# A change to a kernel

A Trainium2 kernel in raw Bass. Each change is traced through the code before it is run; then its result is given, and at the end why.

## The inputs

From the reference program:

~~~python
kernel_name = 'mk_gps_d2_gnn_r16_1be55d'
~~~

The reference program's inputs, by name, type and shape:

~~~text
x: float32 [625, 768]
src: int32 [10000]
dst: int32 [10000]
edge_type_8: int32 [10000]
L0_gnn_W1: float32 [8, 768, 768]
L0_gnn_root1: float32 [768, 768]
L0_gnn_b1: float32 [768]
L0_gnn_W2: float32 [8, 768, 768]
L0_gnn_root2: float32 [768, 768]
L0_gnn_b2: float32 [768]
L0_mix_W_qkv: float32 [768, 2304]
L0_mix_b_qkv: float32 [2304]
L0_mix_W_proj: float32 [768, 768]
L0_mix_b_proj: float32 [768]
L0_mix_random_features: float32 [256, 64]
L0_ffn_Wg: float32 [768, 8]
L0_ffn_bg: float32 [8]
L0_ffn_W1: float32 [8, 768, 192]
L0_ffn_b1: float32 [8, 192]
L0_ffn_W2: float32 [8, 192, 384]
L0_ffn_b2: float32 [8, 384]
L0_ffn_W3: float32 [8, 384, 768]
L0_ffn_b3: float32 [8, 768]
L1_gnn_W1: float32 [768, 1024]
L1_gnn_a_src1: float32 [4, 256]
L1_gnn_a_dst1: float32 [4, 256]
L1_gnn_b1: float32 [1024]
L1_gnn_g1: float32 [1024]
L1_gnn_be1: float32 [1024]
L1_gnn_Wr1: float32 [768, 1024]
L1_gnn_br1: float32 [1024]
L1_gnn_W2: float32 [1024, 768]
L1_gnn_a_src2: float32 [1, 768]
L1_gnn_a_dst2: float32 [1, 768]
L1_gnn_b2: float32 [768]
L1_gnn_g2: float32 [768]
L1_gnn_be2: float32 [768]
L1_gnn_Wr2: float32 [1024, 768]
L1_gnn_br2: float32 [768]
L1_mix_w_qkv: float32 [768, 2304]
L1_mix_w_proj: float32 [768, 768]
L1_mix_ln_in_g: float32 [768]
L1_mix_ln_in_b: float32 [768]
L1_mix_ln_out_g: float32 [768]
L1_mix_ln_out_b: float32 [768]
L1_ffn_router_w: float32 [768, 8]
L1_ffn_router_b: float32 [8]
L1_ffn_w1: float32 [8, 768, 1152]
L1_ffn_b1: float32 [8, 1152]
L1_ffn_w2: float32 [8, 1152, 768]
L1_ffn_b2: float32 [8, 768]
~~~

## The kernel

This version passes the check below. Parts that the changes do not touch are left out, as marked.

~~~python
from contextlib import ExitStack
import concourse.bass as bass
from concourse import mybir
F32 = mybir.dt.float32
F32R = mybir.dt.float32r
I32 = mybir.dt.int32
I16 = mybir.dt.int16
U16 = mybir.dt.uint16
U32 = mybir.dt.uint32
BF16 = mybir.dt.bfloat16
ALU = mybir.AluOpType
ACT = mybir.ActivationFunctionType
AX = mybir.AxisListType
ds = bass.ds
P = 128
NODES = 625
TILES = 5
FULL = TILES - 1
LAST = NODES - FULL * P
COLS = TILES * P
HALF = COLS // 2
EDGES = 10000
EDGE_ROWS = 125
EDGE_COLS = EDGES // EDGE_ROWS
RELS = 8
DIM = 768
KD = DIM // P
# ... lines 28 to 31 left out
GROUPS = RELS * TILES
SLOT = 2 * P
HOTS = 4
SLOTS = -(-((EDGES + GROUPS * (SLOT - 1)) // SLOT) // HOTS) * HOTS
SUBS = 2 * SLOTS
HEADS0, HEAD0 = 12, 64
PAIRS = HEADS0 // 2
# ... lines 39 to 50 left out
CHOSEN = 2
MORE = NODES * CHOSEN // (SLOT_ROWS + 1)
XSLOTS = EXPERTS + MORE
CHOICES = TILES * CHOSEN
RING = 4
GHEADS, GCOL = 4, 256
# ... lines 57 to 60 left out
NO_EDGE = -1e30
class Unit:
    def __init__(self, first, i=0, per=0):
        self.n = first + per * i
        self.slot = first % 2
        self.loads = 16 * (first // 2 + 1) + 8 * per * i
class Order:
    def __init__(self, eng, sem):
        self.eng, self.sem, self.before, self.n = eng, sem, 0, 0
    def step(self, ins):
        ins.then_inc(self.sem, 1)
        self.n += 1
    def wait(self):
        self.eng.wait_ge(self.sem, self.before + self.n)
    def enter(self, i, per):
        self.start, self.per = self.before + self.n, per
        self.before, self.n = self.start + per * i, 0
    def leave(self, times):
        assert self.n == self.per, (self.n, self.per)
        self.before, self.n = self.start + self.per * times, 0
def build(nc, a, out):
    with ExitStack() as ctx:
        def dram(name, shape, dt):
            return nc.dram_tensor(name, shape, dt, kind="Internal").ap()
        def sem(name):
            return ctx.enter_context(nc.semaphore(name))
        def sems(name, n):
            return [sem(f"{name}{k}") for k in range(n)]
        def allocator(stack):
            def one(name, shape, dt):
                return stack.enter_context(nc.sbuf_tensor(name, shape, dt))
            def pair(name, shape):
                return one(name + "_hi", shape, F32R), one(name + "_lo", shape, F32R)
            return one, pair
# ... lines 95 to 97 left out
        count_dram = dram("counts", (P, TILES * COLS), U16)
        adj_dram = dram("adjacency", (RELS, P, TILES * COLS), U16)
        keep, keep2 = allocator(ctx)
        X = keep("x_rows", [P, TILES, DIM], F32)
        XT = keep2("xt", [P, KD, COLS])
        raw = [keep(f"weight_raw{s}", [P, UNIT], F32) for s in range(2)]
        W = [keep2(f"weight{s}", [P, UNIT]) for s in range(2)]
        ident = keep("ident", [P, P], F32)
# ... lines 106 to 108 left out
        stats = keep("stats", [P, TILES, 2, 6], F32)
        mv = keep("mean_var", [P, TILES, 2], F32)
        std = keep("std", [P, TILES], F32)
        rstd = keep("rstd", [P, TILES], F32)
        bias_rows = keep("bias_rows", [P, 2, DIM], F32)
        bias_row = [bias_rows[:, s, :] for s in range(2)]
        ps = ctx.enter_context(nc.psum_tensor("banks", [P, 8, BANK], F32))
        early = ExitStack()
        er, er2 = allocator(early)
        XN = er("xn_rows", [P, TILES, DIM], F32)
# ... lines 119 to 130 left out
        with ExitStack() as here:
            srt, _ = allocator(here)
# ... lines 133 to 159 left out
        with ExitStack() as here:
            mx, mx2 = allocator(here)
            attnT = mx2("attnT", [P, KD, COLS])
            qT = mx2("qT", [P, COLS])
            kT = mx2("kT", [P, COLS])
            v_f = [mx(f"v_f{s}", [P, WCOL], F32) for s in range(2)]
            phi_k = mx2("phi_k", [P, TILES, FEATS])
            phi_qT = mx2("phi_qT", [P, 2, COLS])
            kv = mx2("kv", [P, 2, 2, P])
# ... lines 169 to 181 stand in the diff
            A_r = [rg(f"a_rel{s}", [P, TILES, COLS], F32R) for s in range(2)]
            xn = rg2("xn", [P, TILES, DIM])
# ... lines 184 to 191 stand in the diff
        XN1 = wide[:, :, 0:DIM]
        count = lt("count", [P, TILES, COLS], U16)
        absent = lt("absent", [P, TILES, COLS], BF16)
        with ExitStack() as here:
            ma, _ = allocator(here)
            Q, K, V = [ma(n, [P, TILES, DIM], F32) for n in ("q_rows", "k_rows", "v_rows")]
# ... lines 198 to 203 stand in the diff
        g_e = [lt(f"att_logit{s}", [P, COLS], F32) for s in range(2)]
        g_p = [lt(f"att_p{s}", [P, COLS], F32) for s in range(2)]
        g_max = lt("att_max", [P, 2], F32)
        g_neg = lt("att_neg", [P, 2], F32)
# ... lines 208 to 227 left out
        with ExitStack() as here:
# ... lines 229 to 247 left out
            gate = fe("gate", [P, TILES, CHOSEN], F32)
# ... lines 249 to 265 left out
            place = fe("place", [P, CHOICES], I32)
# ... lines 267 to 292 left out
        ln_var = sem("ln_var")
        ln_std = sem("ln_std")
        rows_ready = sem("rows_ready")
# ... lines 296 to 317 left out
        slot_done = sem("slot_done")
        adj_out = sem("adj_out")
        rows_hi = sem("rows_hi")
        rows_lo = sem("rows_lo")
        a_in = [sems(f"a_in{layer}_", 2) for layer in range(2)]
        a_ready = sem("a_ready")
        cnt_full, cnt_used = sem("cnt_full"), sem("cnt_used")
        agg_full, agg_val, agg_hi, agg_done = sem("agg_full"), sem("agg_val"), sem("agg_hi"), sem("agg_done")
# ... lines 326 to 343 left out
        slot_ready = [sems(f"slot_ready{n}_", 2) for n in range(2)]
        t_full = sems("t_full", 2)
        t_hi = sems("t_hi", 2)
        t_lo = sems("t_lo", 2)
        eraw_ready = [sems(f"eraw_ready{n}_", RING) for n in range(2)]
        e_hi = sems("e_hi", 2)
        e_lo = sems("e_lo", 2)
        e_used = sems("e_used", 2)
        h_full = sems("h_full", 2)
        h_act = sems("h_act", 2)
        h_lo = sems("h_lo", 2)
# ... lines 355 to 365 stand in the diff
        xl_full = sem("xl_full")
        xl_hi = sem("xl_hi")
        xl_done = sem("xl_done")
# ... lines 369 to 378 left out
        stored = sem("stored")
        U_V = 0
        U_MIX = U_V + 2
        U_PROJ = U_MIX + 2 * PAIRS
        U_ROOT1 = U_PROJ + 2
# ... lines 384 to 393 left out
        OUTPUT = [(2, 2, WCOL, HB0, HC0), (3, 3, YCOL1, HC1, 0)]
        ROWS_AFTER = [0, 2]
        IN_B = [[(HC0, HP0), (HB0, P)], [(HC1, P)]]
# ... lines 397 to 404 left out
        out_rows = [x[:, :, :].rearrange("p k c -> p (k c)").bitcast(F32).rearrange("p (t d) -> p t d", t=TILES) for x in XT]
        LN_FFN, LN_IN1, LN_MIX_IN, LN_MIX_OUT, LN_GAT = [1, 7], 2, 3, 4, [5, 6]
# ... lines 407 to 412 left out
        PR_FFN = [4 * SET, PR_SKIP[1] + DIM // GCOL * TILES]
        GAT = [(GHEADS, 1, KD), (1, DIM // GCOL, GAT1 // P)]
        FREE_A, FREE_B, FREE_C = 4, 2, 2
        FREE_AGG, FREE_TRA, FREE_CNT = 4, 2 * TILES, 2
        AGGS = 2 * KD
# ... lines 418 to 424 stand in the diff
                ins.then_inc(after, 1)
            pe.matmul(dst, s[0], m[1], start=False, stop=False)
            return pe.matmul(dst, s[1], m[0], start=False, stop=stop)
        def at(pair, *idx):
            return pair[0][idx], pair[1][idx]
        def unit_view(slot, k, n, rows=P):
            return [w[0:rows, 0:k * n].rearrange("p (k n) -> p k n", k=k) for w in W4[slot]]
        def chunks(w):
            return w.rearrange("(k p) o -> p k o", p=P)
# ... lines 434 to 440 left out
        def after_phase(eng, n):
            for e in ends:
                eng.wait_ge(ends[e], n)
# ... lines 444 to 464 left out
        def wcols(c):
            return slice(c * WCOL, (c + 1) * WCOL)
        block = ctx.enter_context(nc.Block())
        @block.sync
        def _(sp):
            def load(u, src):
                if not (isinstance(u.n, int) and u.n < 2):
                    sp.wait_ge(unit_ready, u.n - 1)
                rows, k, n = src.shape
# ... lines 474 to 482 stand in the diff
            sp.dma_start(X[0:LAST, FULL, :], x[FULL * P:NODES, :]).then_inc(x_in, 16)
            for t, n in ((src_i, "src"), (dst_i, "dst"), (typ_i, "edge_type_8")):
                sp.dma_start(t[:, :], a[n].rearrange("(p c) -> p c", p=EDGE_ROWS)).then_inc(edges_in, 16)
            qkv = a["L0_mix_W_qkv"].rearrange("(k p) (s o) -> p k s o", p=P, s=3)
            for c in range(2):
                load(Unit(U_V + c), qkv[:, :, 2, wcols(c)])
# ... lines 489 to 515 stand in the diff
                            load(Unit(U_REL[layer] + 2 * b + c, i, 4),
                                 w[ds(2 * i + b, 1), :, :, wcols(c)].rearrange("r p k o -> (r p) k o"))
            def expert_loads(n, units):
                def slot(i, b, expert):
                    for c, w in enumerate(units):
# ... lines 521 to 523 left out
                        sp.wait_ge(e_lo[n], u + 1)
# ... lines 525 to 529 left out
                sp.wait_ge(placed, 2 * (n + 1))
# ... lines 531 to 537 left out
            sp.wait_ge(e_lo[0], RING + SPLITS[0])
            with sp.Fori(0, 3) as i:
                for c in range(2):
                    load(Unit(U_MIX1 + c, i, 2), chunks(a["L1_mix_w_qkv"])[:, :, ds((2 * i + c) * WCOL, WCOL)])
            for c in range(2):
                load(Unit(U_MIX1 + 6 + c), chunks(a["L1_mix_w_proj"])[:, :, wcols(c)])
            for layer in range(2):
                units = DIM // GCOL if layer else GHEADS
                for first, name in ((U_XL, ("L1_gnn_W1", "L1_gnn_W2")), (U_SKIP, ("L1_gnn_Wr1", "L1_gnn_Wr2"))):
                    for c in range(units):
                        load(Unit(first[layer] + c), chunks(a[name[layer]])[:, :, c * GCOL:(c + 1) * GCOL])
# ... lines 549 to 555 stand in the diff
            def split(u, n, rows=P):
                s = u.slot
                pool.wait_ge(raw_ready[s], u.loads)
                if not (isinstance(u.n, int) and u.n < 2):
                    pool.wait_ge(unit_used, u.n - 1)
                hi, lo = at(W[s], slice(0, rows), slice(0, n))
                pool.tensor_tensor(hi, raw[s][0:rows, 0:n], zero_col[0:rows, :].broadcast_to([rows, n]), ALU.add).then_inc(hi_ready, 1)
                pool.wait_ge(hi_ready, u.n + 1)
                pool.tensor_tensor(lo, raw[s][0:rows, 0:n], f32(hi), ALU.subtract).then_inc(unit_ready, 1)
# ... lines 565 to 568 left out
            pool.memset(X[:, FULL, :], 0.0).then_inc(pad_zero, 1)
            pool.memset(ident[:, :], 0.0).then_inc(consts, 1)
# ... lines 571 to 609 left out
            def expert_splits(n):
# ... lines 611 to 619 left out
                pool.sem_inc(e_lo[n], RING)
                units = FFN_UNITS[n]
                def low(i, b):
                    for c, (rows, k, cols) in enumerate(units):
# ... lines 624 to 626 left out
                        pool.tensor_tensor(lo, RAW4[s][0:rows, 0:k * cols], f32(hi), ALU.subtract).then_inc(e_lo[n], 1)
                pool.wait_ge(cleared, 16)
                pool.wait_ge(placed, 2 * (n + 1))
                for t in range(TILES):
                    rows = LAST if t == FULL else P
                    for k in range(CHOSEN):
                        j = t * CHOSEN + k
                        pool.indirect_dma_start(out=slot_rows_dram, out_offset=bass.IndirectOffsetOnAxis(ap=place[0:rows, j:j + 1], axis=0),
                                                in_=XE[0:rows, t, :], in_offset=None).then_inc(sent, 16)
                with pool.Fori(0, XSLOTS // 2) as i:
                    for b in range(2):
# ... lines 638 to 649 stand in the diff
            split_rest(U_MIX1, 4, 2, UNIT)
            split_rest(U_XL[0], GHEADS, 2, KD * GCOL)
            split_rest(U_XL[1], DIM // GCOL, 2, GAT1 // P * GCOL)
            after_phase(pool, 11)
            expert_splits(1)
        @block.scalar
        def _(act):
            def std_of(n):
                act.wait_ge(ln_var, TILES * (n + 1))
                act.activation(std[:, :], mv[:, :, 1], ACT.Sqrt, bias=eps_col[:, :]).then_inc(ln_std, 1)
            def transposes_hi(start, kd=KD):
                g = start
                for t in range(TILES):
                    for ks in groups_of(kd):
                        (into, k), n = chunk_of(ks[0]), len(ks)
                        act.wait_ge(tr_full, g + 1)
                        act.activation(into[0][:, k:k + n, t * P:(t + 1) * P], ps[:, g % 8, 0:n * P].rearrange("p (k n) -> p k n", k=n),
                                       ACT.Copy).then_inc(tr_hi, 1)
# ... lines 668 to 684 left out
            for s in range(2):
                own = slice(s * HEAD0, (s + 1) * HEAD0)
# ... lines 687 to 692 left out
            with act.Fori(0, PAIRS) as j:
# ... lines 694 to 697 left out
                for s in range(2):
# ... lines 699 to 708 left out
                    act.activation(kv[0][:, :, s, s * HEAD0:(s + 1) * HEAD0], ps[:, 5, 0:2 * P].rearrange("p (m d) -> p m d", m=2)[:, :, s * HEAD0:(s + 1) * HEAD0],
                                   ACT.Copy).then_inc(B_hi, 1)
# ... lines 711 to 717 left out
            def one_hot(s, k):
                act.activation(apart[k % 2][:, :], dst_iota[:, :], ACT.Square, bias=dst_f[:, ds(2 * s + 1, 1)], scale=-1.0).then_inc(apart_ready, 1)
                act.wait_ge(apart_ready, s + 1)
                act.activation(dst_hot[k][:, 1, :], apart[k % 2][:, :], ACT.Relu, bias=f32(ones_r[:, 0:1]), scale=-1.0).then_inc(hot_b, 1)
# ... lines 722 to 725 left out
            with act.Fori(1, SLOTS // HOTS) as i:
                for k in range(HOTS):
                    act.wait_ge(hot_b, HOTS * i + k - 1)
                    act.wait_ge(slot_full, HOTS * i + k - HOTS + 1)
                    one_hot(HOTS * i + k, k)
# ... lines 731 to 746 stand in the diff
                        act.wait_ge(agg_full, layer * AGGS * RELS + AGGS * (2 * i + b + 1))
                        act.activation(A_r[b][:, :, :], A_u[b][:, :, :], ACT.Copy).then_inc(a_ready, 1)
                        for n in range(AGGS):
                            act.wait_ge(agg_val, layer * AGGS * RELS + FREE_AGG + AGGS * (2 * i + b) + n + 1)
                            act.activation(XT[0][:, n // 2, cols_half(n)], agg_f[n % 3][:, :], ACT.Copy).then_inc(agg_hi, 1)
                end_phase(act, "act", (5, 7)[layer])
            def experts(n, router_w, router_b, out_bias, in_biases):
                act.dma_start(gate_raw[:, :, :], chunks(router_w)).then_inc(gate_in, 16)
                act.dma_start(gate_b[:, :], router_b.rearrange("(e o) -> e o", o=1)).then_inc(gate_in, 16)
                act.dma_start(out_b[:, :], out_bias).then_inc(gate_in, 16)
                for m, src in enumerate(in_biases):
                    count, width = IN_B[n][m]
                    act.dma_start(in_b_rows[m][0:EXPERTS * count, 0:width], src.rearrange("e (c p) -> (e c) p", p=width)).then_inc(gate_in, 16)
                std_of(LN_FFN[n])
                transposes_hi(TR_FFN[n])
                for m, (count, width) in enumerate(IN_B[n]):
                    act.wait_ge(in_b_full, 2 * n + m + 1)
                    act.activation(in_b[m][0:width, 0:EXPERTS * count], ps[0:width, 3 + m, 0:EXPERTS * count], ACT.Copy).then_inc(in_b_ready, 1)
# ... lines 765 to 820 left out
            act.dma_start(count[:, :, :].rearrange("p t c -> p (t c)"), count_dram).then_inc(c_in, 16)
            std_of(LN_IN1)
            std_of(LN_MIX_IN)
            transposes_hi(TR_MIX_IN)
            for n, (rows, start) in enumerate(((Q, PR_Q), (K, PR_K))):
                for t in range(TILES):
                    act.wait_ge(prod_used, start + TILES + t + 1)
# ... lines 828 to 833 stand in the diff
            transposes_hi(TR_MIX_OUT)
            end_phase(act, "act", 9)
            transposes_hi(TR_XN1)
            def gat(layer):
                heads, units, kd = GAT[layer]
                tiles = heads * TILES
                heads_seen = layer * GHEADS
                seen = heads_seen * TILES
                XL, PT, a_row = ((XL1, PT1, a_row1), (XL2, PT2, a_row2))[layer]
                def xl_chunk(h, u, t):
# ... lines 844 to 847 left out
                    act.activation(XL[h % len(XL)][0][:, t, u * GCOL:(u + 1) * GCOL], ps[:, n % 2, 0:GCOL], ACT.Copy).then_inc(xl_hi, 1)
# ... lines 849 to 870 left out
                act.wait_ge(xl_done, seen + heads * units * TILES)
                for k, n in enumerate(("be", "br")):
                    act.dma_start(a_row[k][:, :], a[f"L1_gnn_{n}{layer + 1}"].partition_broadcast(P)).then_inc(late_in[layer], 16)
# ... lines 874 to 887 left out
            end_phase(act, "act", 11)
            experts(1, a["L1_ffn_router_w"], a["L1_ffn_router_b"], a["L1_ffn_b2"], [a["L1_ffn_b1"]])
            end_phase(act, "act", 12)
# ... lines 891 to 908 stand in the diff
                        order.step(ins)
            def transposes_lo(start, kd=KD):
                g = start
                for t in range(TILES):
                    for ks in groups_of(kd):
                        (into, k), n = chunk_of(ks[0]), len(ks)
                        vec.wait_ge(tr_hi, g + 1)
                        hi, lo = at(into, slice(None), slice(k, k + n), slice(t * P, (t + 1) * P))
                        vec.tensor_tensor(lo, ps[:, g % 8, 0:n * P].rearrange("p (k n) -> p k n", k=n), f32(hi), ALU.subtract).then_inc(tr_done, 1)
                        g += 1
            def rows_split_lo(n, src):
                for t in range(TILES):
                    vec.wait_ge(rows_hi, TILES * n + t + 1)
                    vec.tensor_tensor(xn[1][:, t, :], src[:, t, :], f32(xn[0][:, t, :]), ALU.subtract).then_inc(rows_lo, 1)
            def add_products(start, rows, bias=None, units=2, cols=WCOL):
                for j in range(units * TILES):
                    g = start + j
                    c, t = j // TILES, j % TILES
                    col = slice(c * cols, (c + 1) * cols)
                    vec.wait_ge(prod_full, g + 1)
                    vec.tensor_tensor(rows[:, t, col], ps[:, g % 8, 0:cols],
                                      rows[:, t, col] if bias is None else bias[:, col], ALU.add).then_inc(prod_used, 1)
            def take_products(start, rows):
                for j in range(SET):
# ... lines 933 to 949 stand in the diff
            vec.wait_ge(x_in, 32)
            vec.wait_ge(pad_zero, 1)
            normalise(0, X, XN)
            transposes_lo(TR_0)
            vec.wait_ge(rf_hi, 2)
            for s in range(2):
                own = slice(s * HEAD0, (s + 1) * HEAD0)
# ... lines 957 to 1025 left out
            with vec.Fori(0, PAIRS) as j:
# ... lines 1027 to 1031 left out
                for s in range(2):
# ... lines 1033 to 1043 left out
                    own = slice(s * HEAD0, (s + 1) * HEAD0)
# ... lines 1045 to 1061 left out
            def one_hot(s, k):
                for half in range(2):
                    vec.tensor_scalar(src_hot[k][:, half, :], dst_iota[:, 0:P], srcl_f[:, ds(2 * s + half, 1)], None, ALU.is_equal)
                vec.tensor_scalar(dst_hot[k][:, 0, :], dst_iota[:, :], dst_f[:, ds(2 * s, 1)], None, ALU.is_equal).then_inc(hot, 1)
            def add_slot(s, k):
                g = vec.value_load(slot_group[0:1, ds(s, 1)], min_val=0, max_val=GROUPS - 1)
                vec.wait_ge(slot_done, FREE_SUM + s)
                block_of = adj[:, ds(g, 1), :].rearrange("p g (h c) -> p (g h) c", h=2)
                vec.tensor_tensor(block_of, block_of, ps[:, 2 * k:2 * k + 2, 0:HALF], ALU.add).then_inc(slot_done, 1)
# ... lines 1071 to 1073 left out
            vec.sem_inc(slot_done, FREE_SUM)
            with vec.Fori(0, SLOTS // HOTS - 1) as i:
                for k in range(HOTS):
                    vec.wait_ge(slot_full, HOTS * i + k + 1)
                    one_hot(HOTS * i + k + HOTS, k)
                    add_slot(HOTS * i + k, k)
# ... lines 1080 to 1101 stand in the diff
                if layer == 1:
                    for t in range(TILES):
                        vec.tensor_scalar(ACC[:, t, :], ACC[:, t, :], 0.0, None, ALU.max).then_inc(rows_ready, 1)
                    rows_split_lo(1, ACC)
                    transposes_lo(TR_H)
                    add_products(PR_ROOT2, X)
                    end_phase(vec, "vec", 6)
                if layer == 0:
                    vec.sem_inc(cnt_used, FREE_CNT)
                    vec.sem_inc(agg_val, FREE_AGG)
                    vec.sem_inc(agg_done, FREE_DONE)
                    vec.sem_inc(tra_used, FREE_TRA)
                with vec.Fori(0, RELS // 2) as i:
                    for b in range(2):
                        for n in range(2):
                            vec.wait_ge(cnt_full, layer * 2 * RELS + 4 * i + 2 * b + n + 1)
                            vec.tensor_scalar(cnt_m[:, n, :], ps[:, 6 + n, 0:HALF], 1.0, None, ALU.max).then_inc(cnt_used, 1)
                        vec.wait_ge(cnt_used, layer * 2 * RELS + FREE_CNT + 4 * i + 2 * b + 2)
# ... lines 1120 to 1123 left out
                        for n in range(AGGS + 1):
                            if n < AGGS:
                                vec.wait_ge(agg_full, layer * AGGS * RELS + FREE_BUF * AGGS + AGGS * (2 * i + b) + n + 1)
                                vec.wait_ge(agg_done, layer * AGGS * RELS + AGGS * (2 * i + b) + n + 1)
                                vec.tensor_tensor(agg_f[n % 3][:, :], ps[:, n % 4, 0:HALF], inv[b][:, n % 2, :], ALU.mult).then_inc(agg_val, 1)
                            if n > 0:
                                m = n - 1
# ... lines 1131 to 1136 stand in the diff
                            vec.wait_ge(tra_used, layer * 2 * TILES * RELS + 2 * TILES * (2 * i + b) + n + 1)
                            vec.tensor_tensor(rows[:, t, wcols(c)], rows[:, t, wcols(c)], ps[:, 4 + n % 2, 0:WCOL], ALU.add).then_inc(tra_used, 1)
                order.leave(RELS // 2)
                end_phase(vec, "vec", (5, 7)[layer])
            def experts(n):
                normalise(LN_FFN[n], X, XE)
# ... lines 1143 to 1146 left out
                vec.tensor_tensor(gate_w[1][:, :, :], gate_raw[:, :, :], f32(gate_w[0][:, :, :]), ALU.subtract).then_inc(gate_split, 1)
                every = [P, TILES, EXPERTS]
                vec.wait_ge(gate_full, 2 * n + 1)
                vec.tensor_scalar(halves(scoresT[:, :]), ps[0:EXPERTS, 0:2, 0:HALF], gate_b[:, :], None, ALU.add).then_inc(scoresT_ready, 1)
# ... lines 1151 to 1166 left out
                for k in range(CHOSEN):
                    src = values if k == 0 else others
# ... lines 1169 to 1262 left out
                _, units, cols, _, _ = OUTPUT[n]
                def rows_lo(i, b):
                    for q in range(Q_T):
                        vec.wait_ge(t_hi[n], 3 * (2 * i + b) + q + 1)
                        hi, lo = at(XT, slice(None), slice(2 * q, 2 * q + 2), slice(b * SLOT_ROWS, (b + 1) * SLOT_ROWS))
                        vec.tensor_tensor(lo, ps[:, T_BANK + q, :].rearrange("p (k n) -> p k n", k=2), f32(hi), ALU.subtract).then_inc(t_lo[n], 1)
                def slot(i, b, last):
                    for g, (unit, _, width, _, into, _) in enumerate(steps):
                        vec.wait_ge(h_act[n], FREE_H + 2 * len(steps) * i + b * len(steps) + g + 1)
                        vec.tensor_tensor(hT[1][0:width, into, :], hidden_at(g, width)[1], f32(hT[0][0:width, into, :]),
                                          ALU.subtract).then_inc(h_lo[n], 1)
# ... lines 1274 to 1279 left out
                        vec.tensor_copy(y_rows[b][:, half, c * cols:(c + 1) * cols], ps[:, 2 + y % 2, 0:cols]).then_inc(y_used[n], 1)
                vec.sem_inc(h_lo[n], FREE_LO)
                vec.sem_inc(t_lo[n], FREE_T)
# ... lines 1283 to 1307 stand in the diff
            order.step(vec.reciprocal(inv_norm[:, :, :], norm_m[:, :, :]))
            order.wait()
            vec.wait_ge(prod_used, PR_V + SET)
            for t in range(TILES):
                vec.scalar_tensor_tensor(K[:, t, :], K[:, t, :], inv_norm[:, 1, t:t + 1], V[:, t, :], ALU.mult, ALU.mult).then_inc(kv_rows, 1)
            vec.wait_ge(kv_full, 2)
            for t in range(TILES):
# ... lines 1315 to 1323 stand in the diff
            def gat(layer):
                heads, units, kd = GAT[layer]
                tiles = heads * TILES
                heads_seen = layer * GHEADS
                seen = heads_seen * TILES
                XL, PT, a_row = ((XL1, PT1, a_row1), (XL2, PT2, a_row2))[layer]
                width = units * GCOL
# ... lines 1331 to 1399 left out
                for g in range(tiles + 4):
# ... lines 1401 to 1409 left out
                    if h + 1 < heads:
                        xl_chunk(h + 1, 0, t)
                        if t == FULL:
                            diagonal(h + 1)
                rows = wide if layer == 0 else wide[:, :, 0:DIM]
                bias, gain = (row1["b"], row1["g"]) if layer == 0 else bias_row
                vec.wait_ge(o_used, seen + tiles)
# ... lines 1417 to 1427 stand in the diff
                        mine = rows[:, t, c * GCOL:(c + 1) * GCOL]
                        vec.wait_ge(prod_full, n + 1)
                        vec.scalar_tensor_tensor(mine, mine, 0.0, ps[:, n % 8, 0:GCOL], ALU.max, ALU.add).then_inc(prod_used, 1)
                    vec.wait_ge(prod_used, PR_SKIP[0] + heads * TILES)
                    for t in range(TILES):
# ... lines 1433 to 1441 stand in the diff
                    add_products(PR_SKIP[1], rows, units=units, cols=GCOL)
                    vec.wait_ge(prod_used, PR_SKIP[1] + units * TILES)
                    for t in range(TILES):
                        order.step(vec.tensor_tensor(X[:, t, :], X[:, t, :], rows[:, t, :], ALU.add))
# ... lines 1446 to 1453 left out
        def _(pe):
            def transposes(start, src, ready=None, kd=KD):
                g = start
                for t in range(TILES):
                    if ready is not None:
                        pe.wait_ge(rows_ready, ready + t + 1)
# ... lines 1460 to 1543 left out
            with pe.Fori(0, SLOTS // HOTS) as i:
                for k in range(HOTS):
                    pe.wait_ge(hot, HOTS * i + k + 1)
                    pe.wait_ge(hot_b, HOTS * i + k + 1)
                    pe.wait_ge(slot_done, HOTS * i + k + 1)
                    for n in range(2):
                        for half in range(2):
# ... lines 1551 to 1563 stand in the diff
            for layer in range(2):
                if layer == 1:
                    transposes(TR_H, ACC, ROWS_H)
                    pe.wait_ge(tr_done, 4 * TILES)
                    products(PR_ROOT2, U_ROOT2, chunk_of)
                    end_phase(pe, "pe", 6)
                if layer == 0:
                    pe.sem_inc(agg_full, FREE_BUF * AGGS)
                with pe.Fori(0, RELS // 2) as i:
                    for b in range(2):
                        pe.wait_ge(a_ready, layer * RELS + FREE_BUF + 2 * i + b + 1)
                        for n in range(2):
                            pe.wait_ge(cnt_used, layer * 2 * RELS + 4 * i + 2 * b + n + 1)
                            for t in range(TILES):
                                ins = pe.matmul(ps[:, 6 + n, 0:HALF], ones_r[:, :], A_r[b][:, t, cols_half(n)], start=(t == 0), stop=(t == TILES - 1))
                            ins.then_inc(cnt_full, 1)
                        for n in range(AGGS):
                            pe.wait_ge(agg_val, layer * AGGS * RELS + AGGS * (2 * i + b) + n + 1)
                            k = slice((n // 2) * P, (n // 2 + 1) * P)
                            for t in range(TILES):
                                for part in range(2):
# ... lines 1585 to 1598 stand in the diff
                            used()
                end_phase(pe, "pe", (5, 7)[layer])
            def experts(n):
# ... lines 1602 to 1604 left out
                for m, (count, width) in enumerate(IN_B[n]):
                    pe.transpose(ps[0:width, 3 + m, 0:EXPERTS * count], in_b_rows[m][0:EXPERTS * count, 0:width],
                                 ident[0:EXPERTS * count, 0:EXPERTS * count]).then_inc(in_b_full, 1)
# ... lines 1608 to 1647 left out
                def slot(i, b, last):
                    def weights(u):
                        pe.wait_ge(e_lo[n], RING + (2 * i + b) * len(sizes) + u + 1)
                        rows, k, width = sizes[u]
# ... lines 1652 to 1654 left out
                    for g, (u, col, width, src, _, _) in enumerate(steps):
# ... lines 1656 to 1660 left out
                        rows, k_of, _ = sizes[u]
                        pe.wait_ge(h_act[n], done + g + places_left(n, g))
                        full, _ = hidden_at(g, width)
# ... lines 1664 to 1684 left out
                pe.sem_inc(e_used[n], RING)
                pe.sem_inc(t_full[n], FREE_IN)
                rows_t(0, 0)
                slot_pairs(pe, slot)
            experts(0)
            end_phase(pe, "pe", 8)
            transposes(TR_MIX_IN, XM, ROWS_MIX_IN)
            pe.wait_ge(tr_done, TR_MIX_IN + SET)
# ... lines 1693 to 1698 stand in the diff
                    rows = LAST if t == FULL else P
                    ins = pe.matmul(ps[:, c, 0:WCOL], f32(ones_r[0:rows, :]), K[0:rows, t, wcols(c)], start=(t == 0), stop=(t == FULL))
                ins.then_inc(kv_full, 1)
            transposes(TR_MIX_OUT, Q, ROWS_MIX_OUT)
# ... lines 1703 to 1707 left out
            def gat(layer):
                heads, units, kd = GAT[layer]
# ... lines 1710 to 1712 left out
                XL, PT = ((XL1, PT1), (XL2, PT2))[layer]
# ... lines 1714 to 1799 left out
~~~

## The check

Each version is built for the chip and then run in the instruction-level simulator with its race detector on. The run must end, and the outputs must be finite and agree with the reference within bounds. A version can fail by a data race, a semaphore race, a deadlock, NaN or inf, wrong values, a read of memory that it has not written, or a refusal by the build. The simulator fills memory that was never written with NaN and refuses most reads of bytes that still belong to an earlier tile. The race detector takes semaphore waits and drains, with what follows from them, as order. Queue order serves between TensorE's matmuls and transposes, except in the row-tile case below; on another engine it does not order a compute instruction's write after an earlier compute instruction's read, whatever the distance. It also counts as data races, when nothing orders them, two engines on one PSUM bank and 32-partition quadrant, reads included; two matmuls from different row tiles of one tiling mode into one bank and quadrant; and two Pool instructions in which different Q7 cores both read or both write the same 16 partitions, the cores being counted from each operand's start partition. A wait on an engine's compute instruction covers its earlier compute instructions. Most reads of SBUF or PSUM bytes last written under another tensor's name are refused, padding included.

## Change 1, to the kernel above

~~~diff
--- before.py
+++ after.py
@@ -169,13 +169,9 @@
         with ExitStack() as here:
             aj, _ = allocator(here)
             adj = aj("adj", [P, GROUPS, COLS], U16)
-            with ExitStack() as there:
-                hot_of, _ = allocator(there)
-                src_hot = [hot_of(f"src_hot{s}", [P, 2, P], BF16) for s in range(HOTS)]
-                dst_hot = [hot_of(f"dst_hot{s}", [P, 2, COLS], BF16) for s in range(HOTS)]
-                apart = [hot_of(f"apart{s}", [P, COLS], F32) for s in range(2)]
-            csum = aj("csum", [P, TILES, COLS], F32)
-            count_out = aj("count_out", [P, TILES, COLS], U16)
+            src_hot = [aj(f"src_hot{s}", [P, 2, P], BF16) for s in range(HOTS)]
+            dst_hot = [aj(f"dst_hot{s}", [P, 2, COLS], BF16) for s in range(HOTS)]
+            apart = [aj(f"apart{s}", [P, COLS], F32) for s in range(2)]
         early.close()
         with ExitStack() as here:
             rg, rg2 = allocator(here)
@@ -184,8 +180,9 @@
             A_u = [rg(f"a_stage{s}", [P, TILES, COLS], U16) for s in range(2)]
             cnt_m = rg("cnt_m", [P, 2, HALF], F32)
             inv = [rg(f"inv{s}", [P, 2, HALF], F32) for s in range(2)]
+            agg_f = [rg(f"agg_f{s}", [P, HALF], F32) for s in range(3)]
             ACC = rg("acc_rows", [P, TILES, DIM], F32)
-            agg_f = [rg(f"agg_f{s}", [P, HALF], F32) for s in range(3)]
+            counts = rg("counts_all", [P, TILES, COLS], U16)
         late = ExitStack()
         lt, lt2 = allocator(late)
         wide = lt("wide_rows", [P, TILES, GAT1], F32)
@@ -198,6 +195,7 @@
             XM = Q
             in_gain, in_shift = bias_row
             out_gain, out_shift, square = [ma(n, [P, DIM], F32) for n in ("out_gain", "out_shift", "square")]
+            csum = ma("csum", [P, TILES, COLS], F32)
             norm = ma("norm", [P, 2, TILES], F32)
             norm_m = ma("norm_m", [P, 2, TILES], F32)
             inv_norm = ma("inv_norm", [P, 2, TILES], F32)
@@ -355,11 +353,13 @@
         y_full = sems("y_full", 2)
         y_used = sems("y_used", 2)
         y_out = [sems(f"y_out{n}_", 2) for n in range(2)]
-        back = sems("back", 2)
+        back = sems("back", TILES)
         mix_in, kv_rows, kv_full, norm_done = sem("mix_in"), sem("kv_rows"), sem("kv_full"), sem("norm_done")
+        c_added = sem("c_added")
+        c_out, c_in = sem("c_out"), sem("c_in")
         c_ready = sem("c_ready")
         c_full, c_done = sem("c_full"), sem("c_done")
-        c_out, c_in = sem("c_out"), sem("c_in")
+        rows_done = sem("rows_done")
         logit_ready = sem("logit_ready")
         gat_in = sems("gat_in", 2)
         late_in = sems("late_in", 2)
@@ -418,7 +418,6 @@
         FREE_BUF = 2
         FREE_DONE = 3
         FREE_SUM = HOTS
-        LAST_PHASE = 12
         def mm3(pe, dst, s, m, start, stop, after=None):
             ins = pe.matmul(dst, s[0], m[0], start=start, stop=False)
             if after is not None:
@@ -474,9 +473,11 @@
                 dst = raw[u.slot][0:rows, 0:k * n].rearrange("p (k n) -> p k n", k=k)
                 sp.dma_start(dst, src).then_inc(raw_ready[u.slot], 16)
             def store():
-                sp.dma_start(out[0:FULL * P, :].rearrange("(t p) d -> p t d", p=P), X[:, 0:FULL, :]).then_inc(stored, 16)
-                sp.dma_start(out[FULL * P:NODES, :], X[0:LAST, FULL, :]).then_inc(stored, 16)
-                sp.wait_ge(stored, 32)
+                for t in range(TILES):
+                    rows = LAST if t == FULL else P
+                    sp.wait_ge(rows_done, t + 1)
+                    sp.dma_start(out[t * P:t * P + rows, :], X[0:rows, t, :]).then_inc(stored, 16)
+                sp.wait_ge(stored, 16 * TILES)
             x = a["x"]
             sp.dma_start(X[:, 0:FULL, :], x[0:FULL * P, :].rearrange("(t p) d -> p t d", p=P)).then_inc(x_in, 16)
             sp.wait_ge(pad_zero, 1)
@@ -489,27 +490,26 @@
             with sp.Fori(0, PAIRS) as j:
                 for c in range(2):
                     load(Unit(U_MIX + c, j, 2), qkv[:, :, c, ds(j * P, P)])
-            for c in range(2):
-                load(Unit(U_PROJ + c), chunks(a["L0_mix_W_proj"])[:, :, wcols(c)])
             sp.wait_ge(scattered, 16 * EDGE_COLS)
             sp.dma_start(sorted_sb[:, :], sorted_dram.rearrange("(p c) o -> p (c o)", p=P)).then_inc(sorted_in, 16)
+            for first, name in ((U_PROJ, "L0_mix_W_proj"), (U_ROOT1, "L0_gnn_root1")):
+                for c in range(2):
+                    load(Unit(first + c), chunks(a[name])[:, :, wcols(c)])
             sp.wait_ge(slot_done, FREE_SUM + SLOTS)
             sp.dma_start(adj_dram.rearrange("r p c -> p r c"), adj[:, :, :].rearrange("p (r t) c -> p r (t c)", r=RELS)).then_inc(adj_out, 16)
-            sp.wait_ge(c_done, TILES)
-            sp.dma_start(count_dram, count_out[:, :, :].rearrange("p t c -> p (t c)")).then_inc(c_out, 16)
             sp.wait_ge(adj_out, 16)
-            for c in range(2):
-                load(Unit(U_ROOT1 + c), chunks(a["L0_gnn_root1"])[:, :, wcols(c)])
-            after_phase(sp, 4)
             for layer in range(2):
                 w = a[("L0_gnn_W1", "L0_gnn_W2")[layer]].rearrange("r (k p) o -> r p k o", p=P)
                 if layer == 1:
                     for c in range(2):
                         load(Unit(U_ROOT2 + c), chunks(a["L0_gnn_root2"])[:, :, wcols(c)])
-                    after_phase(sp, 6)
+                    sp.wait_ge(c_added, FREE_BUF + RELS)
+                    sp.dma_start(count_dram, counts[:, :, :].rearrange("p t c -> p (t c)")).then_inc(c_out, 16)
                 with sp.Fori(0, RELS // 2) as i:
                     for b in range(2):
                         sp.wait_ge(a_ready, layer * RELS + 2 * i + b + 1)
+                        if layer == 0:
+                            sp.wait_ge(c_added, 2 * i + b + 1)
                         sp.dma_start(A_u[b][:, :, :].rearrange("p t c -> p (t c)"),
                                      adj_dram[ds(2 * i + b, 1), :, :].rearrange("r p c -> (r p) c")).then_inc(a_in[layer][b], 16)
                         for c in range(2):
@@ -549,7 +549,6 @@
             w1 = a["L1_ffn_w1"].rearrange("e (k p) o -> e p k o", p=P)
             w2 = a["L1_ffn_w2"].rearrange("e (k p) o -> e p k o", p=P)
             expert_loads(1, [w1[:, :, :, wcols(c)] for c in range(3)] + [w2[:, :, :, c * YCOL1:(c + 1) * YCOL1] for c in range(3)])
-            after_phase(sp, LAST_PHASE)
             store()
         @block.gpsimd
         def _(pool):
@@ -638,12 +637,12 @@
                         low(i, b)
                 for b in range(2):
                     pool.wait_ge(y_out[n][b], 16 + 16 * (XSLOTS // 2))
-                for k in range(CHOSEN):
-                    for t in range(TILES):
-                        rows = LAST if t == FULL else P
+                for t in range(TILES):
+                    rows = LAST if t == FULL else P
+                    for k in range(CHOSEN):
                         j = t * CHOSEN + k
                         pool.indirect_dma_start(out=out_rows[k][0:rows, t, :], out_offset=None, in_=slot_out_dram[n],
-                                                in_offset=bass.IndirectOffsetOnAxis(ap=place[0:rows, j:j + 1], axis=0)).then_inc(back[k], 16)
+                                                in_offset=bass.IndirectOffsetOnAxis(ap=place[0:rows, j:j + 1], axis=0)).then_inc(back[t], 16)
             after_phase(pool, 7)
             expert_splits(0)
             pool.wait_ge(e_used[0], RING + SPLITS[0])
@@ -731,16 +730,15 @@
             end_phase(act, "act", 3)
             act.wait_ge(adj_out, 16)
             act.wait_ge(cleared, 16)
-            act.wait_ge(c_out, 16)
+            act.sem_inc(a_ready, FREE_BUF)
             rows_split_hi(XN, lambda t: None)
             end_phase(act, "act", 4)
             for layer in range(2):
                 if layer == 1:
                     rows_split_hi(ACC, lambda t: act.wait_ge(rows_ready, ROWS_H + t + 1))
                     transposes_hi(TR_H)
+                    act.wait_ge(c_out, 16)
                     end_phase(act, "act", 6)
-                if layer == 0:
-                    act.sem_inc(a_ready, FREE_BUF)
                 with act.Fori(0, RELS // 2) as i:
                     for b in range(2):
                         act.wait_ge(a_in[layer][b], 16 * i + 16)
@@ -828,6 +826,10 @@
                     if n * TILES + t > 0:
                         act.wait_ge(norm_done, n * TILES + t)
                     act.activation(square[:, :], rows[:, t, :], ACT.Square, accum_out=norm[:, n, t:t + 1]).then_inc(norm_done, 1)
+            for t in range(TILES):
+                act.wait_ge(c_full, t + 1)
+                act.activation(count[:, t, 0:FULL * P], ps[:, 4 + 2 * (t % 2), 0:FULL * P], ACT.Copy)
+                act.activation(count[:, t, FULL * P:COLS], ps[:, 4 + 2 * (t % 2) + 1, 0:P], ACT.Copy).then_inc(c_done, 1)
             act.wait_ge(norm_done, 2 * TILES)
             act.activation(norm[:, :, :], norm[:, :, :], ACT.Sqrt).then_inc(norm_done, 1)
             std_of(LN_MIX_OUT)
@@ -891,18 +893,28 @@
         @block.vector
         def _(vec):
             order = Order(vec, vec_order)
-            def normalise(n, src, dst, ready=True, width=DIM):
-                for t in range(TILES):
-                    for c in range(2):
-                        order.step(vec.bn_stats(stats[:, t, c, :], src[:, t, c * width // 2:(c + 1) * width // 2]))
+            def row_stats(src, t, width=DIM):
+                for c in range(2):
+                    order.step(vec.bn_stats(stats[:, t, c, :], src[:, t, c * width // 2:(c + 1) * width // 2]))
+            def normalise(n, src, dst, ready=True, width=DIM, gain=None, shift=None, counted=False):
+                if not counted:
+                    for t in range(TILES):
+                        row_stats(src, t, width)
                 order.wait()
                 for t in range(TILES):
                     vec.bn_aggr(mv[:, t, :], stats[:, t, :, :]).then_inc(ln_var, 1)
+                if gain is not None:
+                    vec.wait_ge(ln_var, TILES * (n + 1))
+                    for t in range(TILES):
+                        order.step(vec.scalar_tensor_tensor(dst[:, t, :], src[:, t, :], mv[:, t, 0:1], gain[:, :], ALU.subtract, ALU.mult))
                 vec.wait_ge(ln_std, n + 1)
                 order.step(vec.reciprocal(rstd[:, :], std[:, :]))
                 order.wait()
                 for t in range(TILES):
-                    ins = vec.tensor_scalar(dst[:, t, :], src[:, t, :], mv[:, t, 0:1], rstd[:, t:t + 1], ALU.subtract, ALU.mult)
+                    if gain is None:
+                        ins = vec.tensor_scalar(dst[:, t, :], src[:, t, :], mv[:, t, 0:1], rstd[:, t:t + 1], ALU.subtract, ALU.mult)
+                    else:
+                        ins = vec.scalar_tensor_tensor(dst[:, t, :], dst[:, t, :], rstd[:, t:t + 1], shift[:, :], ALU.mult, ALU.add)
                     if ready:
                         ins.then_inc(rows_ready, 1)
                     else:
@@ -933,17 +945,6 @@
                     c, t = j // TILES, j % TILES
                     vec.wait_ge(prod_full, start + j + 1)
                     vec.tensor_copy(rows[:, t, wcols(c)], ps[:, (start + j) % 8, 0:WCOL]).then_inc(prod_used, 1)
-            def scale_shift(rows, gain, shift, ready):
-                order.wait()
-                for t in range(TILES):
-                    order.step(vec.tensor_tensor(rows[:, t, :], rows[:, t, :], gain[:, :], ALU.mult))
-                order.wait()
-                for t in range(TILES):
-                    ins = vec.tensor_tensor(rows[:, t, :], rows[:, t, :], shift[:, :], ALU.add)
-                    if ready:
-                        ins.then_inc(rows_ready, 1)
-                    else:
-                        order.step(ins)
             def add_bias(rows, bias):
                 for t in range(TILES):
                     order.step(vec.tensor_tensor(rows[:, t, :], rows[:, t, :], bias[:, :], ALU.add))
@@ -1080,22 +1081,14 @@
             for k in range(HOTS):
                 vec.wait_ge(slot_full, SLOTS - HOTS + k + 1)
                 add_slot(SLOTS - HOTS + k, k)
-            vec.wait_ge(slot_done, FREE_SUM + SLOTS)
-            order.step(vec.tensor_reduce(csum[:, :, :], adj[:, :, :].rearrange("p (r t) c -> p t c r", r=RELS), AX.X, ALU.add))
-            order.wait()
-            for t in range(TILES):
-                own = csum[:, t, t * P:(t + 1) * P]
-                vec.tensor_tensor(own, own, ident[:, :], ALU.add).then_inc(c_ready, 1)
-            for t in range(TILES):
-                vec.wait_ge(c_full, t + 1)
-                order.step(vec.tensor_copy(count_out[:, t, 0:FULL * P], ps[:, 4 + 2 * (t % 2), 0:FULL * P]))
-                vec.tensor_copy(count_out[:, t, FULL * P:COLS], ps[:, 4 + 2 * (t % 2) + 1, 0:P]).then_inc(c_done, 1)
             end_phase(vec, "vec", 3)
-            vec.wait_ge(adj_out, 16)
-            rows_split_lo(0, XN)
             vec.wait_ge(bias_in, 64)
             add_products(PR_ROOT1, ACC, bias_row[0])
             add_bias(X, bias_row[1])
+            vec.wait_ge(adj_out, 16)
+            rows_split_lo(0, XN)
+            vec.memset(counts[:, :, :], 0).then_inc(c_added, 1)
+            vec.sem_inc(c_added, FREE_BUF - 1)
             end_phase(vec, "vec", 4)
             for layer in range(2):
                 rows = (ACC, X)[layer]
@@ -1131,6 +1124,10 @@
                                 vec.wait_ge(agg_hi, layer * AGGS * RELS + AGGS * (2 * i + b) + m + 1)
                                 vec.tensor_tensor(XT[1][:, m // 2, cols_half(m)], agg_f[m % 3][:, :], f32(XT[0][:, m // 2, cols_half(m)]),
                                                   ALU.subtract).then_inc(agg_done, 1)
+                        if layer == 0:
+                            vec.wait_ge(a_in[0][b], 16 * i + 16)
+                            vec.wait_ge(c_added, FREE_BUF + 2 * i + b)
+                            vec.tensor_tensor(counts[:, :, :], counts[:, :, :], A_u[b][:, :, :], ALU.add).then_inc(c_added, 1)
                         for n in range(2 * TILES):
                             c, t = n // TILES, n % TILES
                             vec.wait_ge(tra_full, layer * 2 * TILES * RELS + 2 * TILES * (2 * i + b) + n + 1)
@@ -1283,25 +1280,33 @@
                 vec.sem_inc(y_used[n], FREE_Y)
                 rows_lo(0, 0)
                 slot_pairs(vec, slot)
-                for k in range(CHOSEN):
-                    vec.wait_ge(back[k], 16 * TILES * (n + 1))
-                    order.wait()
-                    for t in range(TILES):
-                        rows = slice(0, LAST if t == FULL else P)
-                        order.step(vec.scalar_tensor_tensor(X[rows, t, :], out_rows[k][rows, t, :], gate[rows, t, k:k + 1], X[rows, t, :], ALU.mult, ALU.add))
-                order.wait()
+                for t in range(TILES):
+                    rows = slice(0, LAST if t == FULL else P)
+                    vec.wait_ge(back[t], 16 * CHOSEN * (n + 1))
+                    for k in range(CHOSEN):
+                        ins = vec.scalar_tensor_tensor(X[rows, t, :], out_rows[k][rows, t, :], gate[rows, t, k:k + 1], X[rows, t, :], ALU.mult, ALU.add)
+                        if n == 0 or k == 0:
+                            order.step(ins)
+                            order.wait()
+                        else:
+                            ins.then_inc(rows_done, 1)
+                    if n == 0:
+                        row_stats(X, t)
             experts(0)
             end_phase(vec, "vec", 8)
-            normalise(LN_IN1, X, XN1, ready=False)
-            order.wait()
-            normalise(LN_MIX_IN, XN1, XM, ready=False)
+            normalise(LN_IN1, X, XN1, ready=False, counted=True)
+            order.wait()
             vec.wait_ge(mix_in, 64)
-            scale_shift(XM, in_gain, in_shift, True)
+            normalise(LN_MIX_IN, XN1, XM, gain=in_gain, shift=in_shift)
             transposes_lo(TR_MIX_IN)
+            vec.wait_ge(c_in, 16)
+            order.step(vec.tensor_copy(csum[:, :, :], count[:, :, :]))
+            order.wait()
+            for t in range(TILES):
+                own = csum[:, t, t * P:(t + 1) * P]
+                vec.tensor_tensor(own, own, ident[:, :], ALU.add).then_inc(c_ready, 1)
             for start, rows in ((PR_Q, Q), (PR_K, K), (PR_V, V)):
                 take_products(start, rows)
-            vec.wait_ge(c_in, 16)
-            order.step(vec.tensor_scalar(absent[:, :, :], count[:, :, :], 0.0, NO_EDGE, ALU.is_equal, ALU.mult))
             vec.wait_ge(norm_done, 2 * TILES + 1)
             order.step(vec.tensor_scalar(norm_m[:, :, :], norm[:, :, :], NORM_EPS, None, ALU.max))
             order.wait()
@@ -1315,9 +1320,10 @@
                 rows = Q[:, t, :].rearrange("p (c n) -> p c n", c=2)
                 order.step(vec.scalar_tensor_tensor(rows, rows, inv_norm[:, 0, t:t + 1], ps[:, 0:2, 0:WCOL], ALU.mult, ALU.mult))
             order.wait()
-            normalise(LN_MIX_OUT, Q, Q, ready=False)
-            scale_shift(Q, out_gain, out_shift, True)
+            normalise(LN_MIX_OUT, Q, Q, gain=out_gain, shift=out_shift)
             transposes_lo(TR_MIX_OUT)
+            vec.wait_ge(c_done, TILES)
+            order.step(vec.tensor_scalar(absent[:, :, :], count[:, :, :], 0.0, NO_EDGE, ALU.is_equal, ALU.mult))
             add_products(PR_MIX1, X)
             end_phase(vec, "vec", 9)
             transposes_lo(TR_XN1)
@@ -1417,11 +1423,10 @@
                 for t in range(TILES):
                     order.step(vec.tensor_tensor(rows[:, t, :], rows[:, t, :], bias[:, :], ALU.add))
                 order.wait()
-                normalise(LN_GAT[layer], rows, rows, ready=False, width=heads * width)
+                vec.wait_ge(late_in[layer], 32)
+                normalise(LN_GAT[layer], rows, rows, ready=False, width=heads * width, gain=gain, shift=a_row[0])
+                order.wait()
                 if layer == 0:
-                    vec.wait_ge(late_in[0], 32)
-                    scale_shift(rows, gain, a_row[0], False)
-                    order.wait()
                     for j in range(heads * TILES):
                         n = PR_SKIP[0] + j
                         c, t = j // TILES, j % TILES
@@ -1433,9 +1438,6 @@
                         vec.tensor_tensor(rows[:, t, :], rows[:, t, :], a_row[1][:, :], ALU.add).then_inc(rows_ready, 1)
                     transposes_lo(TR_H1, GAT1 // P)
                 else:
-                    vec.wait_ge(late_in[1], 32)
-                    scale_shift(rows, gain, a_row[0], False)
-                    order.wait()
                     for t in range(TILES):
                         order.step(vec.tensor_tensor(rows[:, t, :], rows[:, t, :], a_row[1][:, :], ALU.add))
                     order.wait()
@@ -1551,13 +1553,6 @@
                             ins = pe.matmul(ps[:, 2 * k + n, 0:HALF], src_hot[k][:, half, :], dst_hot[k][:, half, cols_half(n)],
                                             start=(half == 0), stop=(half == 1))
                     ins.then_inc(slot_full, 1)
-            pe.wait_ge(c_ready, TILES)
-            for d in range(TILES):
-                if d >= 2:
-                    pe.wait_ge(c_done, d - 1)
-                for t in range(TILES):
-                    ins = pe.transpose(ps[:, 4 + 2 * (d % 2) + t // FULL, (t % FULL) * P:(t % FULL + 1) * P], csum[:, t, d * P:(d + 1) * P], ident[:, :])
-                ins.then_inc(c_full, 1)
             end_phase(pe, "pe", 3)
             products(PR_ROOT1, U_ROOT1, chunk_of)
             end_phase(pe, "pe", 4)
@@ -1585,14 +1580,17 @@
                                     ins = pe.matmul(ps[:, n % 4, 0:HALF], xn[part][:, t, k], A_r[b][:, t, cols_half(n)],
                                                     start=(t == 0 and part == 0), stop=(t == FULL and part == 1))
                             ins.then_inc(agg_full, 1)
-                        pe.wait_ge(agg_done, layer * AGGS * RELS + FREE_DONE + AGGS * (2 * i + b + 1))
                         for c in range(2):
                             pe.wait_ge(unit_ready, U_REL[layer] + 4 * i + 2 * b + c + 1)
                             w = unit_view(c, KD, WCOL)
                             for t in range(TILES):
                                 n = c * TILES + t
                                 pe.wait_ge(tra_used, layer * 2 * TILES * RELS + FREE_TRA - 2 + 2 * TILES * (2 * i + b) + n + 1)
+                                if n == 2:
+                                    pe.wait_ge(agg_done, layer * AGGS * RELS + FREE_DONE + AGGS * (2 * i + b + 1))
                                 for k in range(KD):
+                                    if n == 0:
+                                        pe.wait_ge(agg_done, layer * AGGS * RELS + FREE_DONE + AGGS * (2 * i + b) + 2 * k + 1)
                                     ins = mm3(pe, ps[:, 4 + n % 2, 0:WCOL], at(XT, slice(None), k, slice(t * P, (t + 1) * P)), at(w, slice(None), k),
                                               k == 0, k == KD - 1)
                                 ins.then_inc(tra_full, 1)
@@ -1693,6 +1691,13 @@
             for n, start in enumerate((PR_Q, PR_K, PR_V)):
                 products(start, U_MIX1 + 2 * n, chunk_of)
             pe.wait_ge(prod_used, PR_V + SET)
+            pe.wait_ge(c_ready, TILES)
+            for d in range(TILES):
+                if d >= 2:
+                    pe.wait_ge(c_done, d - 1)
+                for t in range(TILES):
+                    ins = pe.transpose(ps[:, 4 + 2 * (d % 2) + t // FULL, (t % FULL) * P:(t % FULL + 1) * P], csum[:, t, d * P:(d + 1) * P], ident[:, :])
+                ins.then_inc(c_full, 1)
             pe.wait_ge(kv_rows, TILES)
             for c in range(2):
                 for t in range(TILES):
~~~

### Trace

1. Hunks in order.
 - SBUF: `src_hot`, `dst_hot`, `apart` follow `adj`; `csum` moves to the phase-9 stack; `count_out` goes; `agg_f` precedes `ACC`; `counts` is new.
 - Semaphores: `back` becomes TILES wide; `c_added`, `rows_done` are new; `LAST_PHASE` goes.
 - Sync: `store` per tile, PROJ/ROOT1 loads moved, `after_phase(sp, 4)` and `(sp, 6)` removed, counts stored in layer 1.
 - Pool: gathers go tile by tile.
 - Scalar: `a_ready` seeded earlier, `c_out` wait moved, `c_full` copies into `count` from banks 4-7.
 - Vector: `row_stats`, fused gain/shift in `normalise`, ACC products before the `adj_out` wait, `counts` memset and adds, new expert tail, `csum` in phase 9, `absent` later.
 - Tensor: transposes of `csum` in phase 9, finer `agg_done` waits.

2. Does `ACC`, now written before `adj_out`, meet `adj` under the store? From the base of `early`: two `A_r` 25600 bytes, `xn` pair 30720 (to 56320), `A_u` 12800 (69120), `cnt_m` 2560 (71680), `inv` 5120 (76800), `agg_f` 3840 (80640), `ACC` to 96000, `counts` to 102400. `XN` takes 15360, then left-out tensors of h bytes, then `adj` 51200, ending at 66560+h. `ACC` is clear while h is at most 14080. The left-out lines decide h; visible names there (index and iota rows) are small. No fault is shown.

3. Does an early `A_u` load hit live bytes? `A_u` spans 56320-69120, over `adj` and perhaps `src_hot`. Sync first waits `slot_done` for all slots (Vector adds, which waited Tensor's `slot_full`) and then `adj_out`. Both earlier users have finished. `xn` and `counts` writes follow `adj_out` waits on their own engines.

4. Sync order of loads: PROJ now comes after `scattered`. If Pool split PROJ before scattering, both would wait; those Pool lines are left out. Vector's left-out sort lines stand before the pair loop, and Pool would have to keep the sort behind PROJ for a cycle. ROOT1's second load needs only PROJ splits, not slots.

5. `a_ready` seed 2. Copy r brings it to 3+r. Sync's layer-1 wait for r=0 is 9, which is copy 6, the last Scalar reader of `A_u[0]`. The removed phase-6 wait also protected nothing on `raw`, gated by `unit_ready`.

6. `c_added`: `vec.memset(counts...).then_inc(c_added, 1)` then `vec.sem_inc(c_added, FREE_BUF - 1)`, total 2. Add r waits 2+r and leaves 3+r. Sync waits r+1: r=0 needs 1; r=2 needs 3, add 0; r=7 needs 8, add 5, the last reader of the same `A_u` slot. The store waits 10, all eight adds. Before layer 1 the same wait covers Vector's reads of `A_u`.

7. Can the wait for 1 be met by two increments? The `sem_inc` is a sequencer instruction, and the Trainium skill (PSUM page) says such an increment may fire while the engine instruction before it is in flight. So value 1 may come from either. That wait protects nothing of `counts`: `A_u[0]` is free already. The only consumer of the memset is add 0, which waits 2, hence both. Both increments are from one engine and no wait depends on which arrives; a strict detector could still object. This stays a residual risk.

8. Tensor's `agg_done`: increment m belongs to chunk m//2, half m%2. At n=0 the wait is 3+12r+2k+1, so half 0 of chunk k. n=1 reads columns 128-255, below HALF=320, and all half-0 chunks are covered by k=5 (11 increments). n=2 reads 256-383 and waits all 12. Banks 4 and 5 do not meet Vector's reads of banks 0-3. The next relation's XT writes depend on an `agg_full` issued after these matmuls.

9. Is there a cycle in relations? Load r needs add r-2, which needs `a_in` of r-2 and the agg results of r-2, none of which needs load r. Closed. `c_out`: Sync stores after ROOT2 loads; Scalar waits before its phase 6 end; ROOT2 products do not depend on it.

10. Phase 9. `count` is loaded by Scalar after the earlier `c_out` wait. Vector waits `c_in`, copies U16 to F32, steps, waits, adds ident: `c_ready` 5. The old path stored the transpose; now it is transposed after the load, so the meaning agrees. Tensor waits `prod_used` PR_V+SET and `c_ready`. d=0 writes banks 4,5; d=1 banks 6,7; d=2 waits `c_done` 1; d=4 waits 3. Scalar overwrites `count` after `c_full`, which follows Vector's read. kv uses banks 0,1.

11. Could TR_MIX_OUT meet Scalar's last reads of banks 4-7? Its rows follow `ln_std`, which Scalar raises after all the `count` copies; `rows_ready` carries that to Tensor. `absent` waits `c_done` 5. Scalar's wait on `c_full` needs V taken, and Vector takes V without needing the square-root step. No cycle. `csum` adds 12800 bytes to the phase-9 stack, whose total cannot be formed.

12. `normalise` with gain: `bn_aggr` raises `ln_var`, Vector waits it before reading the mean, steps (x-mean)*gain, and `order.wait()` after the reciprocal covers both before `dst*rstd+shift`. The algebra matches the old scale and shift. `stats` reuse: `ln_std` came after Scalar's `ln_var` wait, so earlier `bn_aggr` reads are done. LN_IN1's statistics come from `row_stats(X, t)` after `order.wait()`. In `gat`, `late_in` DMAs are issued after `xl_done`, before that norm's needs.

13. Expert tail: each `back[t]` gets two DMAs, 32 then 64; the waits match. k=1 reads k=0's X after `order.wait()`. For n=1 `rows_done` rises to 5; Sync stores tile t at t+1, rows 113 for the last, and waits 80. Removing the phase-12 wait leaves no unordered X read.

14. Weighing: no certain fault is found. The riskiest new access is the counts add on `A_u`, closed by Sync's `c_added` wait of r+1. Lesser risks are the mixed increments of step 7 and the left-out space h and Pool order. The forecast is a pass.

Verdict before the run: it passes the check (chance of passing: 70 in 100).

### Result

The version failed with a semaphore race.

~~~text
SemaphoreRace: SP (I-15777) waits for semaphore $229 c_added >= 1, which can be met by DVE (I-4247) (incremented it to 1) and also by DVE (I-4248) (incremented it to 2): on hardware the wait may pass after either.
~~~

## Trying a fix

Step 7 found it: SP's `c_added` >= 1 on $229 can pass after DVE I-4247, the memset, or I-4248, the `sem_inc`. The repair must put the seed after the memset's increment; a Vector wait between them does so and keeps the total of 2.

~~~diff
--- before.py
+++ after.py
@@ -1089,4 +1089,5 @@
             rows_split_lo(0, XN)
             vec.memset(counts[:, :, :], 0).then_inc(c_added, 1)
+            vec.wait_ge(c_added, 1)
             vec.sem_inc(c_added, FREE_BUF - 1)
             end_phase(vec, "vec", 4)
~~~

Value 1 now always means the memset, and the `sem_inc` comes after the increment that SP's wait counts. Each add already waits for the full earlier count, so the later values stay ordered. The new wait follows its own memset and cannot deadlock, and no count or space changes. What remains is a fault that this stop hid, in the overlaid memory or the phase-9 transposes; neither shows one in the printed lines. Chance of passing: 74 in 100.

The patched version passed the check.

The run confirms the repair under the check; the patched version was not run on a chip. The patch cures the reported ambiguity and keeps the whole change. It gives up only that Vector could run ahead of the memset to the seed. The "must" before the run was too strong: seeding before the memset, as `act.sem_inc(a_ready, FREE_BUF)` precedes its copies, is another place to mend, because the memset's increment would then come after the seed that Sync's wait counts, but no run tested it.

## Why change 1 failed

The settled rule for a wait for at least a count is that an increment it did not count, and by which it can also be met, must come after the wait or after the increments it counted. The seed had neither order: as the PSUM page of the Trainium skill says, a sequencer-only instruction waits only for earlier ones to be dispatched. Before the change `c_added` did not exist, and `after_phase(sp, 4)` held back the layer-0 loads.

On a chip the early pass looks harmless (not run). Sync then loads `A_u[0]`, which the memset does not touch, and `adj_out` was already waited for. Sync's wait for 2 and add 0's wait for 2 need both increments. So only the checker objects.

The trace in hindsight. Step 7 found the place and then dismissed it. It noted that "value 1 may come from either" and that "a strict detector could still object", yet called this "a residual risk" because the wait protects nothing of `counts`. It assumed that an ambiguous wait is judged by the data behind it, while the check's list names a semaphore race beside the data race. Its "no wait depends on which arrives" holds for the data, but Sync's wait for 1 can be met by either increment, and that is what the check refuses. Step 6 prints the deciding number, "r=0 needs 1", against a total of 2 from two increments. Step 14 then ranked this certain objection as a lesser risk.

Steps 5 and 6 hold. The removed `after_phase(sp, 6)` also kept the layer-1 `A_u` loads behind layer 0, but the `a_ready` wait for 9 covers Scalar's copies of `A_u[0]`, and the `c_added` wait for 10 before the counts store covers Vector's new reads.

To carry over. When a semaphore is seeded by a bare `sem_inc` right after a `then_inc` on an engine instruction, check whether any wait's threshold lies above the count before both and below the count after both. If so, and the wait can be met by either of the two, they need an order between them, or the one that the wait does not count must be ordered after the wait, even where the data behind the wait is safe.
